# A change to a kernel

A Trainium2 kernel in raw Bass. Each change is traced through the code before it is run; then its result is given, and at the end why.

## The inputs

The reference program's inputs, by name, type and shape:

~~~text
x: float32 [32, 256, 256]
ctx_1024: float32 [32, 77, 256]
g_xattn: float32 [2]
g_ffn: float32 [2]
L0_xattn_Wq: float32 [256, 256]
L0_xattn_bq: float32 [256]
L0_xattn_Wkv: float32 [512, 256]
L0_xattn_bkv: float32 [512]
L0_xattn_Wo: float32 [256, 256]
L0_xattn_bo: float32 [256]
L0_ffn_w_freq_real: float32 [256, 256]
L0_ffn_w_freq_imag: float32 [256, 256]
L0_ffn_bias: float32 [256]
L1_xattn_wq: float32 [256, 256]
L1_xattn_wk: float32 [256, 256]
L1_xattn_wv: float32 [256, 256]
L1_xattn_wo: float32 [256, 256]
L1_xattn_rel_bias: float32 [32, 16]
L1_ffn_gate_w: float32 [8, 256]
L1_ffn_w_up: float32 [8, 512, 256]
L1_ffn_w_down: float32 [8, 256, 512]
L1_ffn_expert_bias: float32 [8]
~~~

## The kernel

This version passes the check below. Parts that the changes do not touch are left out, as marked.

~~~python
import math
from contextlib import ExitStack, contextmanager
import numpy as np
import concourse.bass as bass
from concourse import mybir
F32, F32R, BF16 = mybir.dt.float32, mybir.dt.float32r, mybir.dt.bfloat16
U32, I32 = mybir.dt.uint32, mybir.dt.int32
ALU, ACT, AX = mybir.AluOpType, mybir.ActivationFunctionType, mybir.AxisListType
P = 128
B, T, D = 32, 256, 256
S = 77
H, DH = 16, 16
G, HG = 2, 8
NC, NK = T // P, D // P
# ... lines 15 to 22 left out
TOK = B * T
PAIRS = B // 2
# ... lines 25 to 28 left out
ROW = D + 1
EPS = 1e-5
LINE = T + S - 1
# ... lines 32 to 39 left out
def constants():
# ... lines 41 to 49 left out
    before = p[:, None] < p[None, :]
    k = np.arange(LINE)
    hot = np.zeros((32, LINE))
    hot[buckets(S - 1 - k), k] = 1
    a = 2 * np.pi * (np.outer(np.arange(D), np.arange(D)) % D) / D
    f = np.float32
    return {
        "c_ident": ident.astype(f), "c_head_of_dim": head_of_dim.astype(f), "c_head_of_rest": head_of_rest.astype(f),
        "c_expand": expand.reshape(H, -1).astype(f), "c_before": before.astype(f), "c_hot": hot.astype(f),
# ... lines 59 to 62 left out
def build(nc, a, out):
# ... lines 64 to 71 left out
    with keep:
        sems = {}
        def sem(name):
            if name not in sems:
                sems[name] = keep.enter_context(nc.semaphore(name))
            return sems[name]
# ... lines 78 to 82 left out
        token_id = sbuf(keep, "token_id", [P, NC])
        gates = sbuf(keep, "gates", [P, 4])
        first_row = sbuf(keep, "first_row", [P, E])
        tile_table = sbuf(keep, "tile_table", [1, 2 * NT], I32)
        sb1 = lambda name, shape, dt=F32: sbuf(part1, name, shape, dt)
        w_hi = sb1("w_hi", [P, 9, NK, D], F32R)
        w_lo = sb1("w_lo", [P, 9, NK, D], F32R)
        wg_hi = sb1("wg_hi", [P, NK, E], F32R)
        wg_lo = sb1("wg_lo", [P, NK, E], F32R)
        wg_raw = sb1("wg_raw", [P, NK, E])
        head_of_dim = sb1("head_of_dim", [P, HG])
        head_of_rest = sb1("head_of_rest", [P, HG])
        expand = sb1("expand", [H, G, KEYS], F32R)
        ident_b = sb1("ident_b", [P, P], BF16)
        ident_r = sb1("ident_r", [P, P], F32R)
        before_b = sb1("before_b", [P, P], BF16)
        ones_b = sb1("ones_b", [P, P], BF16)
        iota_e = sb1("iota_e", [P, E])
        bq = sb1("bq", [P, G])
        bk = sb1("bk", [P, 2, G])
        bv_row = sb1("bv_row", [P, D])
        bo_row = sb1("bo_row", [P, D])
# ... lines 105 to 110 stand in the diff
        bias_t = sb1("bias_t", [P, NC, G, KEYS], BF16)
        x = [sb1(f"x{u}", [P, NC, D]) for u in range(2)]
        xn = [sb1(f"xn{u}", [P, NC, D]) for u in range(2)]
        x_end = sb1("x_end", [P, NC, D])
        xr = sb1("xr", [P, NC, D])
        stats = [sb1(f"stats{u}", [P, NC, 6]) for u in range(2)]
        mv = [sb1(f"mv{u}", [P, NC, 2]) for u in range(2)]
        var = [sb1(f"var{u}", [P, NC]) for u in range(2)]
        rstd = [sb1(f"rstd{u}", [P, NC]) for u in range(2)]
        t_hi = [sb1(f"t_hi{u}", [P, NK, T], F32R) for u in range(2)]
        t_lo = [sb1(f"t_lo{u}", [P, NK, T], F32R) for u in range(2)]
        q_hi = [sb1(f"q_hi{u}", [P, G, T], F32R) for u in range(2)]
        q_lo = [sb1(f"q_lo{u}", [P, G, T], F32R) for u in range(2)]
        ctx = [sb1(f"ctx{u}", [P, NK, S]) for u in range(2)]
        c_hi = sb1("c_hi", [P, NK, 2, 2 * S0 + REST], F32R)
        c_lo = sb1("c_lo", [P, NK, 2, 2 * S0 + REST], F32R)
        SP = S + 1
        k_hi = sb1("k_hi", [P, 2, G, 2, SP], F32R)
        k_lo = sb1("k_lo", [P, 2, G, 2, SP], F32R)
        kb_hi = sb1("kb_hi", [P, 2, 2, G, KEYS], F32R)
# ... lines 131 to 136 left out
        neg_mx = [sb1(f"neg_mx{u}", [H, T], F32R) for u in range(2)]
        pr = [sb1(f"pr{u}", [P, G, NJ, T]) for u in range(2)]
        pr_rest = [sb1(f"pr_rest{u}", [REST, G, T]) for u in range(2)]
# ... lines 140 to 142 left out
        score = sb1("score", [P, NC, E])
# ... lines 144 to 147 left out
        hot = sb1("hot", [P, 2, NC, E])
        hot_s = sb1("hot_s", [P, 2, NC, E])
        weight = [sb1(f"weight{u}", [P, 2, NC]) for u in range(2)]
# ... lines 151 to 155 left out
        routed = [sb1(f"routed{u}", [P, 2, NC, ROW]) for u in range(2)]
# ... lines 157 to 170 left out
        half_act = sb1("half_act", [P, 1])
        half_dve = sb1("half_dve", [P, 1])
        fft_in = pr[0][:].rearrange("p g j t -> p (g j t)").rearrange("p (n k d) -> p n k d", n=4, k=NK)
        w_raw = {w: pr[1][:].rearrange("p g j t -> p (g j t)").rearrange("p (n k d) -> p n k d", n=4, k=NK)[:, n]
                 for n, w in enumerate((WQ0, WK0, WO0, WV0))}
        w_raw |= {w: t[:] for w, t in ((WQ1, x[0]), (WK1, x[1]), (WO1, xn[0]), (WV1, xn[1]))}
        WEIGHTS = ((WQ0, "wq0_t"), (WK0, "wk0_t"), (WO0, "wo0_t"), (WV0, "wv0_t"),
                   (WQ1, "L1_xattn_wq"), (WK1, "L1_xattn_wk"), (WO1, "L1_xattn_wo"), (WV1, "L1_xattn_wv"))
        rflat = [r[:].rearrange("p j c d -> p (j c d)") for r in routed]
        fft_neg, fft_ut = (rflat[0][:, n * 512:(n + 1) * 512].rearrange("p (k d) -> p k d", k=NK) for n in range(2))
        fft_vt, wf_full = (rflat[1][:, n * 512:(n + 1) * 512].rearrange("p (k d) -> p k d", k=NK) for n in range(2))
        before_f = x_end[:, 0, 0:P]
        bias_f = pr[0][:].rearrange("p g j t -> p (g j) t")
        bias_rest_f = pr_rest[0][:]
        bias_t_f = pr[1][:].rearrange("p g j t -> p (g j t)").rearrange("p (c g h s) -> p c g h s", c=NC, g=G, h=HG)
        vflat = vb[:].rearrange("p l u n -> p (l u n)")
        expand_raw = vflat[0:H, 0:G * KEYS].rearrange("p (g n) -> p g n", g=G)
        hot_raw = vflat[0:32, 1280:1280 + LINE]
        line_sb = vflat[0:H, 2600:2600 + LINE]
        bias_t_rest_f = vflat[:, 2048:2048 + NC * G * REST].rearrange("p (c g h s) -> p c g h s", c=NC, g=G, h=HG)
# ... lines 191 to 197 stand in the diff
            return bass.AP(t, part0 * row + offset, [[row, parts], *dims])
        sb2 = lambda name, shape, dt=F32: sbuf(part2, name, shape, dt)
        part1.close()
        up_hi = sb2("up_hi", [P, E, NK * HID], F32R)
        up_lo = sb2("up_lo", [P, E, NK * HID], F32R)
        down_hi = sb2("down_hi", [P, E, NH * D], F32R)
        down_lo = sb2("down_lo", [P, E, NH * D], F32R)
        raw = [sb2(f"raw{i}", [P, 1024]) for i in range(4)]
        xe = [sb2(f"xe{i}", [P, ROW]) for i in range(DEEP)]
        ids = [sb2(f"ids{i}", [P, 1], U32) for i in range(DEEP)]
        xt_hi = [sb2(f"xt_hi{i}", [P, NK, P], F32R) for i in range(2)]
        xt_lo = [sb2(f"xt_lo{i}", [P, NK, P], F32R) for i in range(2)]
        relu = [sb2(f"relu{i}", [P, HID]) for i in range(2)]
        h = [sb2(f"h{i}", [P, HID]) for i in range(2)]
        ht_hi = [sb2(f"ht_hi{i}", [P, NH, P], F32R) for i in range(2)]
        ht_lo = [sb2(f"ht_lo{i}", [P, NH, P], F32R) for i in range(2)]
        y = [sb2(f"y{i}", [P, D]) for i in range(DEEP)]
        def passes(hi_a, lo_a, hi_b, lo_b):
            return ((hi_a, hi_b), (lo_a, hi_b), (hi_a, lo_b))
        def cols(t, l, u, g, tile):
# ... lines 218 to 220 left out
        def num(t, per, more):
            return t[0] * per + (t[1] * per + more)
        def wait(engine, name, value):
            if not isinstance(value, int) or value > 0:
                engine.wait_ge(sem(name), value)
        def half(do, a, early, slots):
            def fill(slot):
                for stage, *args in slots.get(slot, ()):
                    do[stage](*args)
# ... lines 230 to 246 left out
            fill(5)
            do["by_key"](*a, 1)
            fill(6)
            do["exp"](*a, 1)
            do["by_key"](*a, 2)
            do["exp"](*a, 2)
            fill(7)
            do["sums"](*a, 0, 0)
            do["sums"](*a, 0, 1)
            fill(8)
            do["sums"](*a, 1, 0)
            fill(9)
            do["sums"](*a, 1, 1)
            fill(10)
        def steps(*parts):
            return {n: [step for part in parts for step in part.get(n, ())] for n in range(1, 11)}
        def ffn_steps(u, t):
            return {1: [("turn", "a0", u, t, False)], 2: [("turn_low", "a0", u, t)], 3: [("output", 0, u, t)], 4: [("norm", 1, u, t)],
                    6: [("turn", "t1", u, t, False)], 7: [("turn_low", "t1", u, t), ("ffn", u, t)], 8: [("norm", 2, u, t)],
                    9: [("turn", "t2", u, t, False), ("turn_low", "t2", u, t)]}
        def router_steps(u, t, more):
# ... lines 268 to 283 stand in the diff
                half(do, (0, t, 0), True, steps(before, {4: [("values", 1, t)], 7: [("values_rest", 1, t)]}, spread_steps(0, 1, t), start_steps(1, t), after))
            def second_half(t, before):
                half(do, (1, t, 0), False, steps(before, ffn_steps(0, t), spread_steps(1, 0, t)))
            def third_half(t, more):
                n = (t[0], t[1] + 1)
                half(do, (0, t, 1), False, steps(ffn_steps(1, t), spread_steps(1, 1, t), {
                    5: [("split_ctx", 0, n), ("split_ctx", 1, n)], 7: [("keys", 0, n)]} if more else {}))
            def fourth_half(t, more):
                n = (t[0], t[1] + 1)
                extra = (spread_steps(0, 0, n), {3: [("keys", 1, n)], 4: [("values", 0, n)], 7: [("values_rest", 0, n)]},
                         start_steps(0, n)) if more else ()
                if more:
                    do["keys_taken"](n)
                half(do, (1, t, 1), True, steps(router_steps(0, t, more), *extra, choose_steps(0, t)))
            start = (0, 0)
            do["loads"](start)
            for u in range(2):
                do["load_x"](u, start)
            for u in range(2):
                do["split_ctx"](u, start)
            for l in range(2):
                do["keys"](l, start)
            for n in range(4):
                do["spread"](0, 0, start, n)
            do["values"](0, start)
            do["values_rest"](0, start)
            do["stats0"](0, start)
            do["norm"](0, 0, start)
            do["turn"]("t0", 0, start, False)
            do["turn_low"]("t0", 0, start)
            first_half(start, {}, {})
            second_half(start, {})
            with fori(0, PAIRS - 1) as it:
                t, n = (it, 0), (it, 1)
                do["loads"](n)
                third_half(t, True)
                do["load_x"](0, n)
                do["store_x"](0, t)
                fourth_half(t, True)
                do["load_x"](1, n)
                do["store_x"](1, t)
                first_half(n, steps(send_steps(0, t), router_steps(1, t, False)), choose_steps(1, t))
                second_half(n, send_steps(1, t))
            t = (PAIRS - 1, 0)
            third_half(t, False)
            do["store_x"](0, t)
            fourth_half(t, False)
            do["store_x"](1, t)
# ... lines 332 to 338 stand in the diff
            up(0, 0)
            x_turn(0, 1)
            h_turn(0, 0)
            up(0, 1)
            for j in range(1, DEEP):
                x_turn(0, j + 1)
                down(0, j - 1)
                h_turn(0, j)
                up(0, j + 1)
            with fori(0, NT // DEEP - 2) as k:
                for j in range(DEEP, 2 * DEEP):
                    x_turn(k, j + 1)
                    down(k, j - 1)
                    h_turn(k, j)
                    up(k, j + 1)
            k = NT // DEEP - 2
            for j in range(DEEP, 2 * DEEP):
                if j + 1 < 2 * DEEP:
                    x_turn(k, j + 1)
                down(k, j - 1)
# ... lines 359 to 364 left out
        def _(sp):
# ... lines 366 to 394 left out
            for e in range(2):
                sp.dma_start(bias_f[e * S0:(e + 1) * S0],
                             bass.AP(line, e * LINE, [[1, S0], [2 * LINE, G * NJ], [1, T]])).then_inc(sem("tab_in"), 16)
            for hh in range(HG):
                sp.dma_start(bias_rest_f[hh * S1:(hh + 1) * S1],
                             bass.AP(line, hh * LINE + S0, [[1, S1], [HG * LINE, G], [1, T]])).then_inc(sem("tab_in"), 16)
            for c in range(NC):
                for g in range(G):
                    start = g * HG * LINE + c * P
                    sp.dma_start(bias_t_f[:, c, g], bass.AP(line, start, [[1, P], [LINE, HG], [1, S0]])).then_inc(sem("tab_in"), 16)
                    sp.dma_start(bias_t_rest_f[:, c, g], bass.AP(line, start + S0, [[1, P], [LINE, HG], [1, S1]])).then_inc(sem("tab_in"), 16)
            sp.wait_ge(sem("zero_ready"), 2)
            sp.dma_start(acc[TOK:TOK + P, :], zero_rows[:, 0:D]).then_inc(sem("acc_zero"), 16)
            sp.wait_ge(sem("setup_vec"), 1)
            sp.wait_ge(sem("setup_act"), 1)
            def loads(t):
                for u in range(2):
                    wait(sp, f"c_hi_ready{u}", num(t, 1, 0))
                    wait(sp, f"c_lo_ready{u}", num(t, 1, 0))
                    sp.dma_start(ctx[u][:], a["ctx_t"][bass.ds(num(t, 2, u), 1), :, :]
                                 .rearrange("b (k p) s -> p (b k) s", p=P)).then_inc(sem(f"ctx_in{u}"), 16)
            def load_x(u, t):
                wait(sp, f"x_added{u}", num(t, 3, 0))
                sp.dma_start(x[u][:], a["x_rows"][bass.ds(num(t, 2 * T, u * T), T), :]
                             .rearrange("(c p) d -> p c d", p=P)).then_inc(sem(f"x_in{u}"), 16)
            def store_x(u, t):
                sp.wait_ge(sem(f"x_added{u}"), num(t, 3, 3))
                sp.dma_start(acc[bass.ds(num(t, 2 * T, u * T), T), :].rearrange("(c p) d -> p c d", p=P), x_end[:])\
                  .then_inc(sem(f"x_out{u}"), 16)
            part1_order({"loads": loads, "load_x": load_x, "store_x": store_x}, sp.Fori)
            sp.wait_ge(sem("ranks_done1"), PAIRS)
            sp.wait_ge(sem("place_ready1"), PAIRS)
            for u in range(2):
                sp.wait_ge(sem(f"routed_ready{u}"), PAIRS)
                sp.wait_ge(sem(f"x_out{u}"), PAIRS * 16)
                sp.wait_ge(sem(f"scattered{u}"), PAIRS * 64)
            sp.wait_ge(sem("table_ready"), 1)
            sp.wait_ge(sem("ended"), 16 * (E + 1))
            for n in range(2 * E):
                if n >= 4:
                    sp.wait_ge(sem("part_hi"), n - 3)
                    sp.wait_ge(sem("part_lo"), n - 3)
                name, k = (("w_up_t", NK), ("w_down_t", NH))[n % 2]
                sp.dma_start(raw[n % 4][:].rearrange("p (k n) -> p k n", k=k),
                             a[name][n // 2].rearrange("(k p) n -> p k n", p=P)).then_inc(sem(f"raw_in{n % 4}"), 16)
            def load(k, j):
                if j >= DEEP:
                    sp.wait_ge(sem("xe_used"), k * DEEP + (j - DEEP + 1))
                    sp.wait_ge(sem("ids_ready"), k * DEEP + (j - DEEP + 1))
                carrier(sp)
                row = sp.value_load(tile_table[0:1, bass.ds(k * DEEP + j, 1)], min_val=0, max_val=IDLE)
                sp.dma_start(xe[j % DEEP][:], sorted_rows[bass.ds(row, P), :]).then_inc(sem(f"xe_in{j % DEEP}"), 16)
            for j in range(DEEP):
                load(0, j)
            with sp.Fori(0, NT // DEEP - 1) as k:
                for j in range(DEEP):
                    load(k, DEEP + j)
# ... lines 452 to 457 stand in the diff
                      allow_small_or_imprecise_dtypes=True).then_inc(sem("consts"), 1)
            pool.iota(first_row[:], pattern=[[CAP, E]], base=0, channel_multiplier=0,
                      allow_small_or_imprecise_dtypes=True).then_inc(sem("consts"), 1)
            pool.iota(run[:], pattern=[[CAP, E]], base=0, channel_multiplier=0,
                      allow_small_or_imprecise_dtypes=True).then_inc(sem("consts"), 1)
            pool.iota(token_id[:], pattern=[[P, NC]], base=0, channel_multiplier=1,
                      allow_small_or_imprecise_dtypes=True).then_inc(sem("consts"), 1)
            pool.iota(tile_table[:, 0:NT], pattern=[[1, NT]], base=0, channel_multiplier=0).then_inc(sem("consts"), 1)
            pool.iota(own_row[:], pattern=[[0, 1]], base=0, channel_multiplier=1,
                      allow_small_or_imprecise_dtypes=True).then_inc(sem("consts"), 1)
            pool.memset(zero_rows[:, 0:D], 0.0).then_inc(sem("zero_ready"), 1)
            pool.iota(zero_rows[:, D:ROW], pattern=[[0, 1]], base=TOK, channel_multiplier=1,
                      allow_small_or_imprecise_dtypes=True).then_inc(sem("zero_ready"), 1)
            pool.wait_ge(sem("bias_t_ready"), 2)
            pool.wait_ge(sem("small_copied"), 5)
            pool.wait_ge(sem("line_done"), 1)
            pool.memset(vb[:], 0.0).then_inc(sem("vb_zero"), 1)
            pool.wait_ge(sem("vb_zero"), 1)
            for e in range(2):
                for l in range(2):
# ... lines 478 to 486 left out
            def split_ctx(u, t):
# ... lines 488 to 492 left out
                                  ctx[u][:, :, None, S0:S].to_broadcast([P, NK, HG, S1]),
                                  c_hi[:, :, u, 2 * S0:].rearrange("p k (h s) -> p k h s", h=HG), ALU.subtract)\
                   .then_inc(sem(f"c_lo_ready{u}"), 1)
            def pow_var(s, u, t):
                pool.wait_ge(sem(f"var_ready{u}"), num(t, 4, s + 1))
                pool.tensor_tensor(rstd[u][:], var[u][:], half_power[:], ALU.pow).then_inc(sem(f"rstd_ready{u}"), 1)
            def norm(s, u, t):
                if s < 2:
                    pool.wait_ge(sem(f"xn_ready{u}"), num(t, 4, s + 1))
                    pool.tensor_tensor(x[u][:], x[u][:], (bo_row, ffn_row)[s][:, None, :].to_broadcast([P, NC, D]), ALU.add)\
                        .then_inc(sem(f"x_biased{u}"), 1)
            def spread(l, u, t, n):
                if n == 0:
                    pool.wait_ge(sem(f"k_hi_ready{l}"), num(t, 1, 1))
                    pool.wait_ge(sem(f"k_lo_ready{l}"), num(t, 1, 1))
                    wait(pool, f"sc_done{u}", num(t, 2 * (G + 1), (l - 1) * (G + 1)))
                to, k = ((kb_hi, k_hi), (kb_lo, k_lo))[n % 2]
                g = n // 2
                mask = head_of_dim[:, :, None]
                pool.tensor_tensor(to[:, l, u, g, 0:MAIN].rearrange("p (h s) -> p h s", h=HG),
                                   k[:, l, g, u, None, 0:S0].to_broadcast([P, HG, S0]), mask.to_broadcast([P, HG, S0]), ALU.mult)
# ... lines 514 to 519 stand in the diff
                pool.wait_ge(sem(f"id_ready{u}"), num(t, 1, 1))
                carrier(pool)
                for j in range(2):
                    for c in range(NC):
# ... lines 524 to 534 stand in the diff
            for e in range(E + 1):
                pool.indirect_dma_start(out=sorted_rows, out_offset=bass.IndirectOffsetOnAxis(ap=ends[:, e:e + 1], axis=0),
                                        in_=zero_rows[:], in_offset=None).then_inc(sem("ended"), 16)
            pool.wait_ge(sem("acc_zero"), 16)
            for u in range(2):
                pool.wait_ge(sem(f"x_out{u}"), 16 * PAIRS)
            with pool.Fori(0, NT // DEEP) as k:
                for j in range(DEEP):
                    pool.wait_ge(sem("y_ready"), k * DEEP + (j + 1))
                    pool.wait_ge(sem("ids_ready"), k * DEEP + (j + 1))
                    pool.wait_ge(sem("added"), k * (DEEP * 16) + j * 16)
                    carrier(pool)
                    pool.indirect_dma_start(out=acc, out_offset=bass.IndirectOffsetOnAxis(ap=ids[j][:], axis=0),
                                            in_=y[j][:], in_offset=None, compute_op=ALU.add).then_inc(sem("added"), 16)
            pool.wait_ge(sem("added"), NT * 16)
        @block.scalar
        def _(act):
            act.wait_ge(sem("small_in"), SMALL)
            act.activation(gates[:], gates[:], ACT.Tanh).then_inc(sem("gates_ready"), 1)
            act.activation(expand[:], expand_raw, ACT.Copy).then_inc(sem("small_copied"), 1)
            act.activation(ident_r[:], ident[:], ACT.Copy).then_inc(sem("small_copied"), 1)
# ... lines 556 to 572 left out
            def split_ctx(u, t):
                act.wait_ge(sem(f"ctx_in{u}"), num(t, 16, 16))
                if u == 0:
                    wait(act, "v_done1", num(t, 2, 0))
# ... lines 577 to 580 left out
            def keys(l, t):
                act.wait_ge(sem(f"k_done{l}"), num(t, 1, 1))
                for u in range(2):
                    wait(act, f"kb_ready{l}{u}", num(t, 4, 0))
# ... lines 585 to 591 left out
            def queries(u, t, l):
                act.wait_ge(sem(f"q_done{u}"), num(t, 2, l + 1))
                for g in range(G):
                    act.activation(q_hi[u][:, g], bankA[:, g * T:(g + 1) * T], ACT.Identity,
                                   bias=bq[:, g:g + 1] if l == 0 else bk[:, 1, g:g + 1]).then_inc(sem(f"q_hi_ready{u}"), 1)
            def turn_max(u, t, l):
                act.wait_ge(sem(f"mt_done{u}"), num(t, 2, l + 1))
                act.activation(neg_mx[u][:], sc[0:H, 0, 0:T], ACT.Copy, scale=-1.0).then_inc(sem(f"neg_mx_ready{u}"), 1)
            def exp(u, t, l, g):
                scale = DH ** -0.5 if l == 0 else 1.0
                if g == 0:
                    wait(act, f"pvc_done{u}", num(t, 2 * NC, l * NC))
# ... lines 604 to 610 left out
            def choose(u, t):
# ... lines 612 to 614 left out
            def weigh(u, t):
                act.wait_ge(sem(f"weight_ready{u}"), num(t, 1, 1))
                wait(act, f"scattered{u}", num(t, 64, 0))
                for j in range(2):
                    for c in range(NC):
                        last = act.activation(routed[u][:, j, c, 0:D], xr[:, c, :], ACT.Copy, scale=weight[u][:, j, c:c + 1])
                last.then_inc(sem(f"routed_ready{u}"), 1)
            part1_order({"split_ctx": split_ctx, "keys": keys, "turn": turn, "queries": queries, "turn_max": turn_max,
                         "exp": exp, "choose": choose, "weigh": weigh}, act.Fori)
# ... lines 624 to 642 left out
        def _(dve):
            links = [0]
            def link(ins, t=(0, 0)):
                links[0] += 1
                ins.then_inc(sem("dve_link"), 1)
                dve.wait_ge(sem("dve_link"), links[0] if isinstance(t[0], int) else t[0] * LINKS + links[0])
            dve.wait_ge(sem("fft_in"), 64)
            dve.tensor_scalar(fft_neg, fft_in[:, 3], -1.0, None, ALU.mult).then_inc(sem("fft_uv_out"), 1)
# ... lines 651 to 656 left out
            link(dve.tensor_scalar(wf_gate[:], gates[:, 2:3], 1.0 / D, None, ALU.mult))
            link(dve.tensor_scalar(bo_row[:], bo_row[:], gates[:, 0:1], None, ALU.mult))
            link(dve.tensor_scalar(ffn_row[:], ffn_row[:], gates[:, 2:3], None, ALU.mult))
            dve.wait_ge(sem("w_in"), 16 * len(WEIGHTS))
            for n, (w, _name) in enumerate(WEIGHTS):
                dve.wait_ge(sem("w_hi_ready"), n + 1)
                scale = gates[:, WO.index(w):WO.index(w) + 1] if w in WO else 1.0
                last = dve.scalar_tensor_tensor(out=w_lo[:, w], in0=w_raw[w], scalar=scale, in1=w_hi[:, w],
                                                op0=ALU.mult, op1=ALU.subtract)
            last.then_inc(sem("w_split"), 1)
            dve.wait_ge(sem("small_copied"), 5)
            dve.tensor_tensor(wg_lo[:], wg_raw[:], wg_hi[:], ALU.subtract).then_inc(sem("w_split"), 1)
            dve.wait_ge(sem("fft_done"), 1)
            dve.tensor_scalar(wf_full, sc[:, 4, :].rearrange("p (k n) -> p k n", k=NK), wf_gate[:, 0:1], None, ALU.mult)\
                .then_inc(sem("wf_sum"), 1)
            dve.wait_ge(sem("wf_sum"), 1)
            dve.wait_ge(sem("w_hi_ready"), len(WEIGHTS) + 1)
            dve.tensor_tensor(w_lo[:, WF], wf_full, w_hi[:, WF], ALU.subtract).then_inc(sem("w_split"), 1)
            dve.wait_ge(sem("bias_hi_ready"), 2)
            dve.tensor_tensor(bias_lo[:, :, 0:NJ, :], bias_f[:].rearrange("p (g j) t -> p g j t", g=G), bias_hi[:, :, 0:NJ, :], ALU.subtract)
# ... lines 677 to 683 stand in the diff
                dve.wait_ge(sem(f"k_hi_ready{l}"), num(t, 1, 1))
                for g in range(G):
                    last = dve.scalar_tensor_tensor(
                        out=k_lo[:, l, g].rearrange("p u s -> p (u s)"), in0=(bankA, bankC)[l][:, g * 2 * SP:(g + 1) * 2 * SP],
                        scalar=bk[:, l, g:g + 1], in1=k_hi[:, l, g].rearrange("p u s -> p (u s)"), op0=ALU.add, op1=ALU.subtract)
                last.then_inc(sem(f"k_lo_ready{l}"), 1)
            def stats_of(s, u, t):
                rows = x_end if s == 3 else x[u]
                if s == 0:
                    dve.wait_ge(sem(f"x_in{u}"), num(t, 16, 16))
                for c in range(NC):
                    last = dve.bn_stats(stats[u][:, c], rows[:, c])
                link(last, t)
                carrier(dve)
                for c in range(NC):
                    last = dve.bn_aggr(mv[u][:, c], stats[u][:, c])
                link(last, t)
                dve.tensor_scalar(var[u][:], mv[u][:, :, 1], EPS, None, ALU.add).then_inc(sem(f"var_ready{u}"), 1)
            def norm(s, u, t):
                dve.wait_ge(sem(f"rstd_ready{u}"), num(t, 4, s + 1))
                if s == 3:
                    wait(dve, f"routed_ready{1 - u}", num(t, 1, u))
                rows, to = (x_end, xr) if s == 3 else (x[u], xn[u])
                for c in range(NC):
                    last = dve.tensor_scalar(to[:, c], rows[:, c], mv[u][:, c, 0:1], rstd[u][:, c:c + 1], ALU.subtract, ALU.mult)
# ... lines 709 to 713 left out
            def add_x(s, u, t):
# ... lines 715 to 717 left out
                else:
                    wait(dve, f"x_out{1 - u}", num(t, 16, 16 * u))
                dve.tensor_tensor((x_end if s == 2 else x[u])[:].rearrange("p c d -> p (c d)"), x[u][:].rearrange("p c d -> p (c d)"),
                                  bankB[:], ALU.add).then_inc(sem(f"x_added{u}"), 1)
                dve.wait_ge(sem(f"x_added{u}"), num(t, 3, s + 1))
                stats_of(s + 1, u, t)
            def values(u, t):
                dve.wait_ge(sem(f"v_done{u}"), num(t, 2, 1))
                for l in range(2):
                    for e in range(2):
# ... lines 728 to 730 left out
                        if l == 0:
                            last = dve.tensor_tensor(dst, src, view(bv_row, e * DH, pat, e * S0, S0), ALU.add)
# ... lines 733 to 735 left out
            def values_rest(u, t):
                dve.wait_ge(sem(f"v_done{u}"), num(t, 2, 2))
                wait(dve, f"v_ready{1 - u}", num(t, 2, 2 * u))
                link(dve.tensor_tensor(v_tmp[:], bankA[0:REST, 0:D], bv_row[0:REST, :], ALU.add), t)
                for g in range(G):
                    mask = head_of_rest[0:REST, :, None].to_broadcast([REST, HG, DH])
                    dve.tensor_tensor(vr[:, 0, u, g, :, 0:DH], v_tmp[:, g * P:(g + 1) * P].rearrange("p (h d) -> p h d", h=HG), mask, ALU.mult)
                    last = dve.tensor_tensor(vr[:, 1, u, g, :, 0:DH], bankA[0:REST, D + g * P:D + (g + 1) * P].rearrange("p (h d) -> p h d", h=HG), mask, ALU.mult)
                last.then_inc(sem(f"v_ready{u}"), 1)
            def queries_low(u, t, l, g):
                dve.wait_ge(sem(f"q_hi_ready{u}"), num(t, 2 * G, l * G + G))
                dve.scalar_tensor_tensor(
                    out=q_lo[u][:, g], in0=bankA[:, g * T:(g + 1) * T], scalar=bq[:, g:g + 1] if l == 0 else bk[:, 1, g:g + 1],
                    in1=q_hi[u][:, g], op0=ALU.add, op1=ALU.subtract).then_inc(sem(f"q_lo_ready{u}"), 1)
            def by_token(u, t, l, n):
                dve.wait_ge(sem(f"m_done{u}"), num(t, 10, l * 5 + n + 1))
                if n < NC * G:
                    b = TOKEN_BANKS[n]
                    c, g = b // G, b % G
                    dve.tensor_reduce(mx[u][:, c, g * HG:(g + 1) * HG], sc[:, b, :].rearrange("p (h s) -> p h s", h=HG),
                                      AX.X, ALU.max).then_inc(sem(f"m_read{u}"), 1)
                else:
                    dve.tensor_reduce(mx_rest[:].rearrange("p c h -> p (c h)"), sc[:, 4, 0:NC * G * REST].rearrange("p (h s) -> p h s", s=S1),
                                      AX.X, ALU.max).then_inc(sem(f"m_read{u}"), 1)
            def join_max(u, t, l):
                dve.wait_ge(sem(f"m_read{u}"), num(t, 10, l * 5 + 5))
                dve.tensor_tensor(mx[u][:], mx[u][:], mx_rest[:], ALU.max).then_inc(sem(f"mx_ready{u}"), 1)
            def sums(u, t, l, c, g):
                if g == 0:
                    return
                o = sc[:, c, 0:H * VW].rearrange("p (h v) -> p h v", v=VW)
                dve.wait_ge(sem(f"pvc_done{u}"), num(t, 2 * NC, l * NC + c + 1))
                link(dve.reciprocal(rden[:, c], o[:, :, DH]), t)
                dve.tensor_tensor(xn[u][:, c].rearrange("p (h d) -> p h d", d=DH), o[:, :, 0:DH],
                                  rden[:, c, :, None].to_broadcast([P, H, DH]), ALU.mult).then_inc(sem(f"attn_ready{u}"), 1)
# ... lines 771 to 776 stand in the diff
                for c in range(NC):
                    last = dve.max(top[:, c], biased[:, c])
                link(last, t)
                carrier(dve)
# ... lines 781 to 787 stand in the diff
                                             top_f[:, :, j:j + 1].to_broadcast([P, NC, E]), ALU.is_equal)
# ... lines 789 to 804 stand in the diff
                link(dve.tensor_tensor(place_e[:], ranks[:, 0:NC * E].rearrange("p (c e) -> p c e", c=NC),
                                       run[:, None, :].to_broadcast([P, NC, E]), ALU.add), t)
                link(dve.tensor_tensor(place_e[:, 1], ranks[:, NC * E:NC * E + E], place_e[:, 1], ALU.add), t)
                for c in range(NC):
                    link(dve.tensor_tensor(run[:], ranks[:, (NC + c) * E:(NC + c + 1) * E], run[:], ALU.add), t)
                for j in range(2):
                    last = dve.tensor_tensor(hot_p[:, j], hot[:, j], place_e[:], ALU.mult)
                link(last, t)
                link(dve.tensor_reduce(place_f[:], hot_p[:], AX.X, ALU.add), t)
                dve.tensor_copy(place[u][:], place_f[:]).then_inc(sem(f"place_ready{u}"), 1)
            @contextmanager
            def loop(start, end):
                before = links[0]
                with dve.Fori(start, end) as it:
                    yield it
                    assert links[0] - before == LINKS, links[0] - before
                links[0] = before + (end - start) * LINKS
            part1_order({
# ... lines 823 to 829 stand in the diff
            after(dve.tensor_scalar(ends_f[:, 0:E], run[:], own_row[:, 0:1], None, ALU.add))
            after(dve.tensor_scalar(ends_f[:, E:E + 1], own_row[:], float(IDLE), None, ALU.add))
            dve.tensor_copy(ends[:], ends_f[:]).then_inc(sem("ends_ready"), 1)
            after(dve.tensor_tensor(count[:], run[:], first_row[:], ALU.subtract))
            after(dve.tensor_scalar(count_i[:], count[:], float(P - 1), None, ALU.add))
            after(dve.tensor_scalar(tiles_i[:], count_i[:], P.bit_length() - 1, None, ALU.arith_shift_right))
            after(dve.tensor_copy(tiles_f[:], tiles_i[:]))
            after(dve.tensor_copy(until[:, 0:1], tiles_f[:, 0:1]))
            for e in range(1, E):
                after(dve.tensor_tensor(until[:, e:e + 1], until[:, e - 1:e], tiles_f[:, e:e + 1], ALU.add))
            after(dve.scalar_tensor_tensor(out=shift[:, 1:E], in0=until[:, 0:E - 1], scalar=float(-P), in1=first_row[:, 1:E],
                                           op0=ALU.mult, op1=ALU.add))
            after(dve.tensor_copy(step_of[:, 0:1], shift[:, 1:2]))
            after(dve.tensor_tensor(step_of[:, 1:E - 1], shift[:, 2:E], shift[:, 1:E - 1], ALU.subtract))
            after(dve.tensor_scalar(rows_f[:], tile_no[:], float(P), None, ALU.mult))
            after(dve.tensor_scalar(expert_f[:], tile_no[:], until[0:1, 0:1], None, ALU.is_ge))
            for e in range(1, E):
                after(dve.tensor_scalar(past[:], tile_no[:], until[0:1, e - 1:e], None, ALU.is_ge))
                after(dve.scalar_tensor_tensor(out=rows_f[:], in0=past[:], scalar=step_of[0:1, e - 1:e], in1=rows_f[:],
                                               op0=ALU.mult, op1=ALU.add))
                if e > 1:
                    after(dve.tensor_tensor(expert_f[:], expert_f[:], past[:], ALU.add))
            after(dve.tensor_scalar(past[:], tile_no[:], until[0:1, E - 1:E], None, ALU.is_lt))
            after(dve.tensor_scalar(rows_f[:], rows_f[:], float(-IDLE), None, ALU.add))
            after(dve.tensor_tensor(rows_f[:], rows_f[:], past[:], ALU.mult))
            after(dve.tensor_scalar(rows_f[:], rows_f[:], float(IDLE), None, ALU.add))
# ... lines 856 to 869 left out
            def up_part(k, j):
                dve.wait_ge(sem("relu_ready"), k * DEEP + (j + 1))
                dve.scalar_tensor_tensor(out=h[j % 2][:], in0=sc[:, 2 + j % 2, :], scalar=0.0, in1=relu[j % 2][:], op0=ALU.max, op1=ALU.mult)\
# ... lines 873 to 879 left out
        def _(pe):
# ... lines 881 to 899 left out
            def keys(l, t):
# ... lines 901 to 903 left out
                if l == 0:
                    wait(pe, "q_lo_ready0", num(t, 2 * G, 0))
# ... lines 906 to 913 left out
            def values(u, t):
                if u == 0:
                    wait(pe, "q_lo_ready1", num(t, 2 * G, 0))
# ... lines 917 to 925 left out
            def turn(name, u, t, more):
# ... lines 927 to 935 left out
                for k in range(NK):
                    for c in range(NC):
                        last = pe.transpose(bankC[:, k * T + c * P:k * T + (c + 1) * P], rows[:, c, k * P:(k + 1) * P], ident[:])
# ... lines 939 to 949 left out
            def output(l, u, t):
                if (u, l) == (0, 0):
                    wait(pe, "place_ready1", num(t, 1, 0))
                if (u, l) == (1, 1):
                    pe.wait_ge(sem("place_ready0"), num(t, 1, 1))
                rows_by(f"a{l}", u, WO[l], t)
            def ffn(u, t):
                rows_by("t1", u, WF, t)
            def queries(u, t, l):
# ... lines 959 to 961 left out
                for g in range(G):
                    part = slice(g * P, (g + 1) * P)
                    last = product(bankA[:, g * T:(g + 1) * T],
                                   [(w[:, WQ[l], k, part], m[:, k]) for k in range(NK) for w, m in passes(w_hi, w_lo, t_hi[u], t_lo[u])])
                last.then_inc(sem(f"q_done{u}"), 1)
            def by_token(u, t, l, n):
# ... lines 968 to 971 left out
                if n in (1, 3):
                    wait(pe, f"attn_ready{1 - u}", num(t, 2 * NC, (l + u) * NC - (n == 1)))
# ... lines 974 to 986 left out
            def by_key(u, t, l, g):
# ... lines 988 to 991 left out
                for gg, j in [(g, j) for j in range(NJ)] if g < G else [(n, NJ) for n in range(G)]:
                    rows = P if j < NJ else REST
                    dst = sc[:, 2 * gg + j // 2, (j % 2) * T:(j % 2 + 1) * T] if j < NJ else sc[0:REST, 4, gg * T:(gg + 1) * T]
# ... lines 995 to 1011 left out
            def gate(u, t):
# ... lines 1013 to 1018 left out
            def places(u, t):
                pe.wait_ge(sem(f"hot_ready{u}"), num(t, 1, 1))
# ... lines 1021 to 1026 left out
            part1_order({
                "keys": keys, "keys_taken": keys_taken, "values": values, "values_rest": values_rest, "turn": turn, "output": output, "ffn": ffn,
                "queries": queries, "by_token": by_token, "turn_max": turn_max, "by_key": by_key, "sums": sums, "gate": gate,
                "places": places,
# ... lines 1031 to 1065 left out
def kernel(**inputs):
# ... lines 1067 to 1071 left out
    arrays["wq0_t"] = arrays.pop("L0_xattn_Wq").T
    arrays["wk0_t"] = kv[:D].T
    arrays["wv0_t"] = kv[D:].T
    arrays["wo0_t"] = arrays.pop("L0_xattn_Wo").T
    arrays["w_gate_t"] = arrays.pop("L1_ffn_gate_w").T
# ... lines 1077 to 1086 left out
    return result[:TOK].reshape(B, T, D)
~~~

## The check

Each version is built for the chip and then run in the instruction-level simulator with its race detector on. The run must end, and the outputs must be finite and agree with the reference within bounds. A version can fail by a data race, a semaphore race, a deadlock, NaN or inf, wrong values, a read of memory that it has not written, or a refusal by the build. The simulator fills memory that was never written with NaN and refuses most reads of bytes that still belong to an earlier tile. The race detector takes semaphore waits and drains, with what follows from them, as order. Queue order serves between TensorE's matmuls and transposes, except in the row-tile case below; on another engine it does not order a compute instruction's write after an earlier compute instruction's read, whatever the distance. It also counts as data races, when nothing orders them, two engines on one PSUM bank and 32-partition quadrant, reads included; two matmuls from different row tiles of one tiling mode into one bank and quadrant; and two Pool instructions in which different Q7 cores both read or both write the same 16 partitions, the cores being counted from each operand's start partition. A wait on an engine's compute instruction covers its earlier compute instructions. Most reads of SBUF or PSUM bytes last written under another tensor's name are refused, padding included.

## Change 1, to the kernel above

~~~diff
--- before.py
+++ after.py
@@ -105,6 +105,7 @@
         ffn_row = sb1("ffn_row", [P, D])
         eb_row = sb1("eb_row", [P, E])
         table = sb1("table", [32, H])
+        rows_each = sb1("rows_each", [P, NC])
         half_power = sb1("half_power", [P, NC])
         bias_hi = sb1("bias_hi", [P, G, NJ + 1, T], F32R)
         bias_lo = sb1("bias_lo", [P, G, NJ + 1, T], F32R)
@@ -191,7 +192,7 @@
         bank_ht = (sc[:, 4], bankC[:])
         SMALL = 16 * 16
         TABLES = 16 * (2 + HG + 4 * NC)
-        LINKS = 56
+        LINKS = 52
         TOKEN_BANKS = (2, 0, 3, 1)
         def view(t, offset, dims, part0=0, parts=P):
             row = t[:].ap[0][0]
@@ -268,16 +269,16 @@
             return {1: [("turn", "a1", u, t, False)], 2: [("turn_low", "a1", u, t)], 3: [("output", 1, u, t)], 4: [("norm", 3, u, t)],
                     6: [("turn", "t3", u, t, more)], 7: [("turn_low", "t3", u, t)], 8: [("gate", u, t), ("choose", u, t)]}
         def choose_steps(u, t):
-            return {10: [("weights", u, t)]}
+            return {9: [("columns", u, t)], 10: [("places", u, t), ("weights", u, t)]}
         def send_steps(u, t):
-            return {1: [("places", u, t)], 3: [("weigh", u, t)], 5: [("send", u, t)]}
+            return {3: [("weigh", u, t)], 5: [("send", u, t)]}
         def start_steps(u, t):
             return {5: [("stats0", u, t)], 7: [("norm", 0, u, t)], 8: [("turn", "t0", u, t, False)], 9: [("turn_low", "t0", u, t)]}
         def spread_steps(l, u, t):
             return {4: [("spread", l, u, t, 0)], 6: [("spread", l, u, t, 1)], 8: [("spread", l, u, t, 2), ("spread", l, u, t, 3)]}
         def part1_order(do, fori):
             every = ("queries", "by_token", "join_max", "queries_low", "turn_max", "by_key", "exp", "sums", "turn", "turn_low", "output",
-                     "norm", "ffn", "gate", "choose", "weights", "places", "stats0", "spread", "weigh", "send", "split_ctx", "keys", "values",
+                     "norm", "ffn", "gate", "choose", "columns", "weights", "places", "stats0", "spread", "weigh", "send", "split_ctx", "keys", "values",
                      "values_rest", "keys_taken", "loads", "load_x", "store_x")
             do = {name: do.get(name, lambda *args: None) for name in every}
             def first_half(t, before, after):
@@ -332,7 +333,7 @@
             for slot in steps(send_steps(0, t), router_steps(1, t, False), choose_steps(1, t)).values():
                 for stage, *args in slot:
                     do[stage](*args)
-            for stage in ("places", "weigh", "send"):
+            for stage in ("weigh", "send"):
                 do[stage](1, t)
         def in_order(fori, up, x_turn, down, h_turn):
             x_turn(0, 0)
@@ -452,6 +453,7 @@
         @block.gpsimd
         def _(pool):
             pool.memset(half_power[:], -0.5).then_inc(sem("consts"), 1)
+            pool.memset(rows_each[:], float(T)).then_inc(sem("consts"), 1)
             pool.memset(bk[:, 1, :], 0.0).then_inc(sem("consts"), 1)
             pool.memset(ones_b[:], 1.0).then_inc(sem("consts"), 1)
             pool.iota(iota_e[:], pattern=[[1, E]], base=0, channel_multiplier=0,
@@ -514,6 +516,26 @@
                 pool.tensor_tensor(to[:, l, u, g, MAIN:KEYS].rearrange("p (h s) -> p h s", h=HG),
                                    k[:, l, g, u, None, S0:S].to_broadcast([P, HG, S1]), mask.to_broadcast([P, HG, S1]), ALU.mult)\
                     .then_inc(sem(f"kb_ready{l}{u}"), 1)
+            def weights(u, t):
+                pool.wait_ge(sem(f"hot_ready{u}"), num(t, 1, 1))
+                wait(pool, f"routed_ready{u}", num(t, 1, 0))
+                wait(pool, f"scattered{u}", num(t, 64, 0))
+                for j in range(2):
+                    last = pool.tensor_tensor(hot_s[:, j], hot[:, j], score[:], ALU.mult)
+                last.then_inc(sem(f"halved{u}"), 1)
+                step = 1
+                for width in (4, 2):
+                    pool.wait_ge(sem(f"halved{u}"), num(t, 3, step))
+                    pool.tensor_tensor(hot_s[:, :, :, 0:width], hot_s[:, :, :, 0:width], hot_s[:, :, :, width:2 * width], ALU.add)\
+                        .then_inc(sem(f"halved{u}"), 1)
+                    step += 1
+                pool.wait_ge(sem(f"halved{u}"), num(t, 3, 3))
+                pool.tensor_tensor(weight[u][:], hot_s[:, :, :, 0], hot_s[:, :, :, 1], ALU.add).then_inc(sem(f"weight_ready{u}"), 1)
+                for j in range(2):
+                    last = pool.tensor_copy(routed[u][:, j, :, D], token_id[:])
+                last.then_inc(sem(f"id_ready{u}"), 1)
+                pool.wait_ge(sem(f"id_ready{u}"), num(t, 1, 1))
+                pool.tensor_tensor(token_id[:], token_id[:], rows_each[:], ALU.add).then_inc(sem("id_next"), 1)
             def send(u, t):
                 pool.wait_ge(sem(f"place_ready{u}"), num(t, 1, 1))
                 pool.wait_ge(sem(f"routed_ready{u}"), num(t, 1, 1))
@@ -524,11 +546,11 @@
                         pool.indirect_dma_start(
                             out=sorted_rows, out_offset=bass.IndirectOffsetOnAxis(ap=place[u][:, j, c:c + 1], axis=0),
                             in_=routed[u][:, j, c, :], in_offset=None).then_inc(sem(f"scattered{u}"), 16)
-            pool.wait_ge(sem("consts"), 9)
+            pool.wait_ge(sem("consts"), 10)
             pool.wait_ge(sem("setup_vec"), 1)
             part1_order({
                 "split_ctx": split_ctx, "stats0": lambda u, t: pow_var(0, u, t), "output": lambda l, u, t: pow_var(2 * l + 1, u, t),
-                "ffn": lambda u, t: pow_var(2, u, t), "norm": norm, "spread": spread, "send": send,
+                "ffn": lambda u, t: pow_var(2, u, t), "norm": norm, "spread": spread, "weights": weights, "send": send,
             }, pool.Fori)
             pool.wait_ge(sem("ends_ready"), 1)
             pool.wait_ge(sem("zero_ready"), 2)
@@ -677,7 +699,7 @@
             dve.tensor_tensor(bias_lo[0:REST, :, NJ, :], bias_rest_f, bias_hi[0:REST, :, NJ, :], ALU.subtract).then_inc(sem("bias_lo_ready"), 1)
             dve.wait_ge(sem("bias_t_ready"), 2)
             dve.wait_ge(sem("bias_lo_ready"), 1)
-            dve.wait_ge(sem("consts"), 9)
+            dve.wait_ge(sem("consts"), 10)
             dve.tensor_copy(half_dve[:], gates[:, 0:1]).then_inc(sem("setup_vec"), 1)
             dve.wait_ge(sem("v_ones"), 16)
             def keys(l, t):
@@ -771,6 +793,7 @@
             def choose(u, t):
                 dve.wait_ge(sem(f"es_ready{u}"), num(t, 1, 1))
                 link(dve.tensor_scalar(e1[:], es[u][:], 1.0, None, ALU.add), t)
+                wait(dve, f"weight_ready{1 - u}", num(t, 1, u))
                 link(dve.reciprocal(score[:], e1[:]), t)
                 link(dve.tensor_tensor(biased[:], score[:], eb_row[:, None, :].to_broadcast([P, NC, E]), ALU.add), t)
                 carrier(dve)
@@ -781,7 +804,7 @@
                 for c in range(NC):
                     last = dve.max_index(top_i[:, c], top[:, c], biased[:, c])
                 link(last, t)
-            def weights(u, t):
+            def columns(u, t):
                 link(dve.tensor_copy(top_f[:], top_i[:, :, 0:2]), t)
                 for j in range(2):
                     last = dve.tensor_tensor(hot[:, j], iota_e[:, None, :].to_broadcast([P, NC, E]),
@@ -789,16 +812,6 @@
                 link(last, t)
                 wait(dve, f"ranks_done{1 - u}", num(t, 1, u))
                 dve.tensor_tensor(hot_sum[:], hot[:, 0], hot[:, 1], ALU.add).then_inc(sem(f"hot_ready{u}"), 1)
-                for j in range(2):
-                    last = dve.tensor_tensor(hot_s[:, j], hot[:, j], score[:], ALU.mult)
-                link(last, t)
-                wait(dve, f"routed_ready{u}", num(t, 1, 0))
-                wait(dve, f"scattered{u}", num(t, 64, 0))
-                dve.tensor_reduce(weight[u][:], hot_s[:], AX.X, ALU.add).then_inc(sem(f"weight_ready{u}"), 1)
-                for j in range(2):
-                    last = dve.tensor_copy(routed[u][:, j, :, D], token_id[:])
-                last.then_inc(sem(f"id_ready{u}"), 1)
-                link(dve.tensor_scalar(token_id[:], token_id[:], float(T), None, ALU.add), t)
             def places(u, t):
                 dve.wait_ge(sem(f"ranks_done{u}"), num(t, 1, 1))
                 ranks = bankB
@@ -823,7 +836,7 @@
                 "keys": keys, "stats0": lambda u, t: stats_of(0, u, t), "norm": norm, "turn_low": turn_low,
                 "output": lambda l, u, t: add_x(2 * l, u, t), "ffn": lambda u, t: add_x(1, u, t), "values": values,
                 "values_rest": values_rest, "queries_low": queries_low, "by_token": by_token, "join_max": join_max, "sums": sums,
-                "choose": choose, "weights": weights, "places": places,
+                "choose": choose, "columns": columns, "places": places,
             }, loop)
             after = link
             after(dve.tensor_copy(tile_no[:], tile_table[:, 0:NT]))
~~~

### Trace

1. The diff, hunk by hunk.
   - `rows_each` [P, NC] fp32 is added to part 1, 8 bytes per partition.
   - `LINKS` goes from 56 to 52.
   - `choose_steps` becomes slot 9 `columns`, slot 10 `places` then `weights`. `send_steps` loses `places`, and so does the tail. `every` gains `columns`.
   - Pool: a memset of `rows_each` increments `consts`.
   - Pool: a new `weights` uses `hot`, `score`, `hot_s`, `weight[u]`, `routed[u]` column D and `token_id`, with semaphores `halved{u}`, `weight_ready{u}`, `id_ready{u}` and `id_next`.
   - The Pool and DVE waits on `consts` go from 9 to 10, and Pool registers `weights`.
   - DVE: `choose` gains a wait on `weight_ready{1-u}`, and `weights` shrinks to `columns`. The product, reduce, id copies, token add and the waits on `routed_ready{u}` and `scattered{u}` leave DVE.

2. Link count. Two links leave per `weights` call (product, token add). Each loop trip runs it for u=0 and u=1, so 4 leave and 56-4=52. `places` still runs once per u in each trip: `places(0,t)` in the fourth half, `places(1,t)` in `first_half(n)`. The tail gets `places(1)` from `choose_steps(1, t)`, so dropping it from the last tuple is right.

3. `consts` gains exactly one increment, and both printed waits move to 10. Waits on it in left-out lines cannot be seen.

4. `halved{u}`. At t=0 the products raise it to 1; the waits are for 1, 2, 3, and the width-4 and width-2 adds raise it to 2 and 3. At t=1 the waits are 4, 5, 6, and at t=15 they are 46, 47, 48. Each increment is waited for before the next, so there is one way to meet each value. Widths 4, 2, 1 need E=8. E's line is left out, but `dve.max` and `top_i[:, :, 0:2]` fit eight columns. One column per row is nonzero, so the pairwise sum equals the reduce.

5. Operand legality. All Pool operands are SBUF and fp32, with at most three free dims, as in `split_ctx`. In-place output equals in0 element for element. Every operand starts at partition 0, so each core keeps its own 16 partitions. The ordinary fp32 path is enough for token ids below 8448.

6. Can DVE overwrite `hot` or `score` while Pool reads them? `choose(1,t)` waits for `weight_ready0` >= t+1 and `choose(0,t)` for `weight_ready1` >= t, before `reciprocal(score)`. `weight_ready` comes from the Pool add after the products, so both reads are covered. `columns` follows in DVE order, behind that wait.

7. `hot_s` is shared by both u. `weights(0,t)` reads it for `weight[0]`, then waits for `id_ready0`, raised by a later Pool instruction. That covers the read before `weights(1,t)` writes the products.

8. `token_id`. The copies read it, the `id_ready` wait follows, then the add. Nothing waits on `id_next`. Does the next copy see the sum? The next call waits for `halved{1-u}`, incremented by Pool instructions after the add, and that covers it. Each call adds 256 after its copies: 0, 256, 512, as before.

9. `weight[u]` and the id column. Pool waits for `routed_ready{u}` >= t and `scattered{u}` >= 64t before the new writes. ACT's read of `weight` and the DMA's read of `routed` are therefore finished.

10. PSUM. PE `places(u)` needs `hot_ready{u}`, which follows `es_ready{u}` and the DVE reads of bankB in `add_x`. The next `output(0,0)` waits for `place_ready1`, and `output(1,1)` waits for `place_ready0` >= t+1. `hot_sum` is rewritten only after `ranks_done{1-u}`. Bank lines inside PE `places` and `gate` are partly left out.

11. Deadlock. DVE `columns` in slot 9 raises `hot_ready`, PE `places` in slot 10 answers with `ranks_done`, and DVE `places` in slot 10 reads it. Pool `weights(0,t)` in slot 10 needs only `hot_ready0`, the earlier `routed_ready0` and its own older scatters. DVE `choose(1,t)` is a half later. No cycle appears.

12. Removed waits. DVE formerly ran `wait(dve, f"scattered{u}", num(t, 64, 0))` before `places(u,t)`. Which other DVE write did it guard? `dve.tensor_copy(place[u][:], place_f[:])` rewrites the offsets that `send(u,t-1)` gives to `indirect_dma_start` as `place[u][:, j, c:c + 1]`.
    - Take u=0, t=1. `send(0,0)` issues four scatters reading `place[0]`, taking `scattered0` to 64.
    - DVE `choose(0,1)` waits for `weight_ready1` >= 1. That comes from `weights(1,0)`, which waited for `hot_ready1` and the zero-valued older waits, not for `scattered0` >= 64.
    - DVE `columns(0,1)` waits for `ranks_done1` >= 1; `places(0,1)` waits for `ranks_done0` >= 2, PE's answer to `hot_ready0`.
    - Pool waits for `scattered0` >= 64 only in `weights(0,1)`, after `places` in slot 10 and on another engine. ACT waits for it in `weigh(0,1)`, a half later.
    The write to `place[0]` thus has no printed path from completion of the scatters that read it.

13. Does `weight_ready1` cover those scatters, being raised by a Pool instruction issued after `send(0,0)`? The Trainium skill's DMA page makes the full completion semaphore the ordering a kernel has, and issuing a DMA does not finish it. Covering would hold only if the offsets counted as read by Pool at issue. The case u=1 is alike: `choose(1,1)` gets `weight_ready0` >= 2, whose `weights(0,1)` waited for `scattered0`, not `scattered1`.

14. `rows_each` at the end. The last Pool add reads it and raises only `id_next`. Part 2 reuses part 1's space behind `scattered{u}` and `ended`, both DMA completions. `send(1)` waits for `id_ready1`, which precedes that add. Whether the left-out `carrier(pool)` orders it cannot be seen; this is a second, weaker suspicion.

15. Weighing. Arithmetic, counts, `hot`, `score`, `hot_s` and slot order hold. The first fault met is `place[0]` at the second pair: DVE overwrites the offset list while the previous pair's scatters are not known to be complete. It needs no bad timing for a detector that works from order. The remaining doubt is whether an offset read counts as Pool's own. The forecast is a data race.

Verdict before the run: it fails with a data race (chance of passing: 27 in 100).

### Result

The version failed with a data race.

~~~text
RaceCondition: Single-core race (core 0)
WRITE(place0) without proper synchronization with prior op READ(place0) that updates scattered0 to 16, but this WRITE only waited on scattered0 >= 0.
Prior Instruction I-588 :  PL DMACopy out=[dt.float32@sorted_rows_set:[[257, 66688], [1, 257]]] in=[dt.float32@routed0_set:[[1028, 128], [1, 257]], dt.uint32@place0_set:[[4, 128], [1, 1]], R[Pool_last_index_586]] queue=qPoolDynamic mode=Copy oob_is_err=True cce_op=AluOpType.bypass single_packet=False ant_dge_precooked=False  update:S[scattered0]+=16
Current Instruction I-1763 : DVE TensorCopy wait:S[dve_link]>=R[DVE_tmp_1760] out=[dt.uint32@place0_set:[[4, 128], [1, 4]]] in=[dt.float32@place_f_set:[[4, 128], [1, 4]]]  update:S[place_ready0]++1
~~~

## Trying a fix

Step 12 found it: DVE's I-1763 rewrites `place0` knowing only `scattered0 >= 0`, while scatter I-588, which reads `place0`, takes it to 16. Waiting for `64t` just before the copy in `places` covers all four scatters, and for u=1 too.

~~~diff
--- before.py
+++ after.py
@@ -825,4 +825,5 @@
                 link(last, t)
                 link(dve.tensor_reduce(place_f[:], hot_p[:], AX.X, ALU.add), t)
+                wait(dve, f"scattered{u}", num(t, 64, 0))
                 dve.tensor_copy(place[u][:], place_f[:]).then_inc(sem(f"place_ready{u}"), 1)
             @contextmanager
~~~

The wait asks only for the previous pair's scatters, already issued by Pool, so it adds no cycle. The next `scattered{u}` increments need `place_ready{u}`, raised after the wait, so the count is safe. `LINKS` stays 52. The remaining risk is the unwaited last add that reads `rows_each` before part 2 reuses its bytes; Pool's later scatters probably cover it. A pass is likely. Chance of passing: 83 in 100.

The patched version failed with a data race.

~~~text
RaceCondition: Single-core race (core 0)
WRITE(up_lo) without proper synchronization with prior op READ(rows_each) which is Pool instruction #1182, but this WRITE is only synchronized with Pool instructions through #1181.
Prior Instruction I-730 :  PL TensorTensor wait:S[id_ready1]>=16 out=[dt.float32@token_id_set:[[2, 128], [1, 2]]] in=[dt.float32@token_id_set:[[2, 128], [1, 2]], dt.float32@rows_each_set:[[2, 128], [1, 2]]] op=AluOpType.add  update:S[id_next]++1
Current Instruction I-2324 : DVE TensorTensor wait:S[part_hi]>=7 out=[dt.float32r@up_lo_set+3072:[[8192, 128], [1, 1024]]] in=[dt.float32@raw2_set:[[1024, 128], [1, 1024]], dt.float32r@up_hi_set+3072:[[8192, 128], [1, 1024]]] op=AluOpType.subtract  update:S[part_lo]++1
~~~

### A second try, on top of the first

The first fault is gone, and one that it hid now shows, the suspicion of step 14. Pool's last `token_id` add (#1182) reads `rows_each`, a part 1 tensor. DVE's write to `up_lo` reuses part 1 space and is ordered only behind Pool #1181. `weights` waits for `id_ready{u}` before that add, which covers the id copies but not the add. The add raises only `id_next`, and nothing waits for `id_next`; the scatters issued later do not cover it either. Pool runs `weights` twice a pair, so `id_next` ends at `2 * PAIRS`, or 32. Pool has to wait for that total after `part1_order` and before the `ended` scatters. SP waits for those before it loads `raw`, and `up_lo` is computed from `raw`, so one wait orders every later reuse.

~~~diff
--- before.py
+++ after.py
@@ -553,4 +553,5 @@
                 "ffn": lambda u, t: pow_var(2, u, t), "norm": norm, "spread": spread, "weights": weights, "send": send,
             }, pool.Fori)
+            pool.wait_ge(sem("id_next"), 2 * PAIRS)
             pool.wait_ge(sem("ends_ready"), 1)
             pool.wait_ge(sem("zero_ready"), 2)
~~~

All 32 increments come from Pool instructions issued before the wait, so it can neither deadlock nor meet an uncounted increment. The `ended` scatters then carry the completed add to SP, and the `raw` loads carry it to DVE. No link or space changes. The run had already reached part 2, so the remaining risk is a part 2 write that does not pass through SP's wait, or a late value error. Chance of passing: 90 in 100.

The patched version passed the check.

The run confirms that the two waits together pass; the patched version was not run on a chip. The first run tested the `place` wait alone and cleared its fault. Both waits cure their faults. DVE gives up only rewriting `place{u}` before the previous pair's scatters end, an overlap that the original lacked too. Pool holds the `ended` scatters for its last add; the same wait for `id_next`, put among SP's waits before the `raw` loads, would serve as well. No printed line reads `token_id` after that last add, so by the printed lines the second race could not have changed the output; the wait orders the read of `rows_each` all the same.

## Why change 1 failed

DVE's own `wait(dve, f"scattered{u}", num(t, 64, 0))`, which stood in `weights` ahead of `places`, protected the offset table as well as the buffers that moved to Pool. The deciding rule comes from the first message: a DMA's offset read ends, for the detector, only at its own completion increment. The Trainium skill's DMA page agrees that the completion semaphore is the ordering an author has.

The second message gives the rule's counterpart: a later scatter's completion did not cover an earlier Pool compute instruction's read. Before the change the last token add was DVE's, under a `link`, and read a constant instead of a tensor.

Chip harm of the first fault is unclear. `weight_ready1` follows a Pool compute instruction issued after those scatters, and the pages make the Pool queue strict FIFO on each Q7 core and have a pair of those cores generate the descriptors. They do not say when the offsets are read. Not run on a chip.

The trace in hindsight. The forecast was right, and step 12 decided it. The arithmetic of steps 2 and 4 holds. The result settles step 13's doubt for the checker: a later Pool compute instruction's increment does not cover a scatter's offset read that Pool has not waited for. Steps 3, 4, 10 and 14 touched left-out lines (other waits on `consts`, E, PE `places` and `gate`, `carrier`). Step 14's second suspicion, called weaker there, was a real fault for the checker: it failed the run as soon as the first one was mended, and the patched version waits for `id_next` at 2 * 16 = 32. A semaphore that nothing waits for, as step 8 noted of `id_next`, was the sign.

To carry over. When a block moves to another engine with its waits, list every later write on the old engine that those waits also protected, including offset tables that an indirect DMA reads. Where nothing else orders such a write after the DMA, give it a wait on the DMA's completion count. Then take the block's last instruction on the new engine: if it reads space that is reused later, there has to be, ahead of the reuse, a wait for its increment or for that of a later compute instruction of the same engine, or an explicit drain of that engine with what follows from it.
